# A change to a kernel

A Trainium2 kernel in Tile. Each change is traced through the code before it is run; then its result is given, and at the end why.

## The kernel

This version passes the check below. Parts that the changes do not touch are left out, as marked.

~~~python
import struct
from contextlib import ExitStack
import concourse.bass as bass
import concourse.tile as tile
from concourse import mybir
from concourse.bass import ds
from concourse.masks import make_identity
from concourse._compat import with_exitstack
F32 = mybir.dt.float32
BF16 = mybir.dt.bfloat16
I32 = mybir.dt.int32
U16 = mybir.dt.uint16
# ... lines 13 to 20 left out
P = 128
# ... lines 22 to 43 left out
):
    nc = tc.nc
    N, C = x.shape
# ... lines 47 to 56 left out
    NB = -(-N // P)
# ... lines 58 to 72 left out
    TW = H * D2
# ... lines 74 to 118 left out
    nc.vector.tensor_scalar(iota_p128, iota_p, float(P), None, op0=ALU.add)
# ... lines 120 to 162 left out
    with ExitStack() as edges:
# ... lines 164 to 177 left out
        nc.vector.tensor_scalar(iota_ps, iota_r, float(P), None, op0=ALU.add)
# ... lines 179 to 181 left out
        gpool = pre.enter_context(tc.tile_pool(name="projg", bufs=3))
        def early(t, fn, *args):
            at((t - TG) / TS, 0, fn, *args)
# ... lines 185 to 216 left out
        def make_keys():
# ... lines 218 to 223 left out
        def deal_keys():
# ... lines 225 to 231 left out
        def exchange_dealt(o):
            for pk, c0, n in dealt:
                v = pk[:, :n].rearrange("p (n s) -> p n s", s=2)
                w = o[:, c0:c0 + n].rearrange("p (n s) -> p n s", s=2)
                nc.vector.tensor_copy(w[:, :, 1], v[:, :, 1])
                nc.vector.tensor_tensor(w[:, :, 0], v[:, :, 0], w[:, :, 1], op=ALU.min)
                nc.vector.tensor_tensor(w[:, :, 1], v[:, :, 0], w[:, :, 1], op=ALU.max)
        def exchange(v, o, d, flip):
            g = 2 * d
            n = ES // g * g
            pairs, stays = [], []
            if n:
                a4 = v[:, :n].rearrange("p (n s d) -> p n s d", s=2, d=d)
                b4 = o[:, :n].rearrange("p (n s d) -> p n s d", s=2, d=d)
                hi = [t[:, :, 1, ::-1] if flip else t[:, :, 1, :] for t in (a4, b4)]
                pairs.append((a4[:, :, 0, :], hi[0], b4[:, :, 0, :], hi[1]))
            r = ES - n
            if r > d:
                lo0, lo1 = (n + g - r, n + d) if flip else (n, n + r - d)
                hi = [t[:, n + d:n + r] for t in (v, o)]
                if flip:
                    hi = [t[:, ::-1] for t in hi]
                pairs.append((v[:, lo0:lo1], hi[0], o[:, lo0:lo1], hi[1]))
                stays = [(n, lo0), (lo1, n + d)]
            elif r:
                stays = [(n, ES)]
            for lo, hi, olo, ohi in pairs:
                nc.vector.tensor_tensor(olo, lo, hi, op=ALU.min)
                nc.vector.tensor_tensor(ohi, lo, hi, op=ALU.max)
            for c0, c1 in stays:
                if c1 > c0:
                    nc.vector.tensor_copy(o[:, c0:c1], v[:, c0:c1])
        steps = []
        half = 1
        while half < ES:
            d, flip = half, True
            while d:
                steps.append((d, flip))
                d, flip = d // 2, False
            half *= 2
        bufs = [None] + [keyb if i % 2 == 0 else keya[:, :ES] for i in range(len(steps))]
        by_row = flat[:P * KS].rearrange("(p c) -> p c", c=KS)
        def keep_gaps():
            nc.sync.dma_start(out=by_row[:, :HK], in_=filler[:, :HK])
            nc.sync.dma_start(out=by_row[:, HK + ES:], in_=filler[:, HK:])
        def keep_keys():
            nc.sync.dma_start(out=by_row[:, HK:HK + ES], in_=bufs[-1].bitcast(I32))
        def first_window():
            few = sp.tile([P, HK], F32, name="few")
            n = sp.tile([P, 1], F32, name="few_n")
            nc.vector.tensor_scalar(few, bufs[-1][:, :HK], of_bits(0x40000000 + (HOT << 8)), None,
                                    op0=ALU.is_lt, op1=ALU.add, accum_out=n)
            nc.vector.tensor_add(first_f[:, 0:1], first_f[:, 0:1], n)
            nc.vector.tensor_copy(first[:, 0:1], first_f[:, 0:1])
        sq = sp.tile([P, KC, H], F32, name="sq")
        tops = sp.tile([P, H], F32, name="tops")
        top = sp.tile([P, 1], F32, name="top")
        low = sp.tile([P, 2], F32, name="low")
        z_bias = sp.tile([P, 2, H], F32, name="z_bias")
        junk2 = sp.tile([P, D], F32, name="junk2")
        def center():
            p_m = ps2.tile([P, 512], F32, name="pm")[:, :HC].rearrange("p (h c) -> p h c", h=H)
            w = [w_sb[:, k, :].rearrange("p (h c) -> p h c", h=H)[:, :, :D] for k in range(KC)]
            for k in range(KC):
                nc.tensor.matmul(p_m, mean_of, w[k], start=(k == 0), stop=(k == KC - 1))
            for k in range(KC):
                nc.vector.tensor_sub(w[k], w[k], p_m)
        def columns(k):
            for h in range(H):
                v = bias[:, h * D:(h + 1) * D] if k == KC else w_sb[:, k, h * D2:h * D2 + D]
                for j, av in ((0, a_bc[:, D:]), (1, a_bc[:, :D])):
                    o = z_bias[:, j, h:h + 1] if k == KC else w_sb[:, k, (D, SE)[j] + h:(D, SE)[j] + h + 1]
                    nc.vector.scalar_tensor_tensor(junk2, v, 1.0, av, op0=ALU.mult, op1=ALU.mult, accum_out=o)
        def bound():
            nc.vector.tensor_mul(sq, w_sb[:, :, D:D2], w_sb[:, :, D:D2])
            p_sq = ps2.tile([P, 512], F32, name="pm")
            for k in range(KC):
                nc.tensor.matmul(p_sq[:, :H], ones_sq, sq[:, k, :], start=(k == 0), stop=(k == KC - 1))
            nc.scalar.activation(tops, p_sq[:, :H], AF.Sqrt, scale=1.001 * C)
        def bias_terms():
            nc.vector.tensor_reduce(top, tops, AX.X, ALU.max)
            nc.vector.tensor_scalar(low[:, 0:1], top, -1.0, None, op0=ALU.mult)
            nc.vector.tensor_scalar(low[:, 1:2], top, -SLOPE, None, op0=ALU.mult)
# ... lines 315 to 328 stand in the diff
                b = b0 + nf
                nc.sync.dma_start(out=xg[:rows_of(b), nf, :], in_=x[b * P:b * P + rows_of(b), :])
            if nf:
                nc.sync.dma_start(out=xg[:, :nf], in_=x[b0 * P:(b0 + nf) * P, :].rearrange("(t p) c -> p t c", p=P))
        def chunk(name, b):
            return node[name, b - b % CH][:, b % CH, :]
        def stats(b):
            st = wp.tile([P, 6], F32, name="st")
            nc.vector.bn_stats(st, chunk("xs", b))
            nc.vector.bn_aggr(mv[:, b, :], st)
        sums_x = sp.tile([P, NB], F32, name="sums_x")
        def act_sum(b):
            junk = wp.tile([P, C], F32, name="junka", bufs=1)
            nc.scalar.activation(junk, chunk("xs", b), AF.Identity, accum_out=sums_x[:, b:b + 1])
        def act_mean(b, n):
            nc.scalar.mul(mv[:, b:b + n, 0], sums_x[:, b:b + n], 1.0 / C)
            nc.scalar.mul(sums_x[:, b:b + n], sums_x[:, b:b + n], -(C ** -1.5))
        def act_var(b):
            junk = wp.tile([P, C], F32, name="junka", bufs=1)
            nc.scalar.activation(junk, chunk("xs", b), AF.Square, scale=C ** -0.5,
                                 bias=sums_x[:, b:b + 1], accum_out=mv[:, b, 1:2])
        def scales(b0, b1):
            n = b1 - b0
            r = rs[:, b0:b1]
            ve = sp.tile([P, NB], F32, name="n1ve")[:, :n]
            gi = sp.tile([P, NB], I32, name="n1gi")[:, :n]
            sq = sp.tile([P, NB], F32, name="n1sq")[:, :n]
            g = gi.bitcast(F32)
            yield nc.vector.tensor_scalar(ve, mv[:, b0:b1, 1], EPS, None, op0=ALU.add)
            yield nc.vector.tensor_single_scalar(gi, ve.bitcast(I32), 1, op=ALU.logical_shift_right)
            yield nc.vector.tensor_scalar(gi, gi, -1.0, float(0x5F375A00), op0=ALU.mult, op1=ALU.add)
            for it in range(3):
                yield nc.vector.tensor_mul(sq, g, g)
                yield nc.vector.scalar_tensor_tensor(sq, sq, -0.5, ve, op0=ALU.mult, op1=ALU.mult)
                yield nc.vector.scalar_tensor_tensor(r if it == 2 else g, sq, 1.5, g,
# ... lines 364 to 370 stand in the diff
            xT = node["xT", b] = wp.tile([P, KC * P], F32, name="xT")
            nc.scalar.copy(xT, node.pop(("pT", b))[:, :KC * P])
        def n_project(b):
            pW = node["pW", b] = pff.tile([P, 512], F32, name="pf")
            xT = node.pop(("xT", b))
            for k in range(KC):
                nc.tensor.matmul(pW[:, :TW], xT[:, k * P:(k + 1) * P], w_sb[:, k, :],
                                 start=(k == 0), stop=(k == KC - 1))
        def n_row(b):
            if b % CH == 0:
                node["tb", b] = gpool.tile([P, CH, TW], F32, name="tb")
            nc.scalar.activation(chunk("tb", b), node.pop(("pW", b))[:, :TW], AF.Identity, scale=rs[:, b:b + 1])
        def n_store(b0):
            n = min(NB, b0 + CH) - b0
            tb = node["tb", b0][:, :n]
            nc.scalar.copy(z_all[:, b0:b0 + n, :], tb[:, :, SE:])
            nc.scalar.activation(tb[:, :, SE:], tb[:, :, D:D2], AF.Exp, scale=SLOPE, bias=low[:, 1:2])
            nc.scalar.activation(tb[:, :, D:D2], tb[:, :, D:D2], AF.Exp, bias=low[:, 0:1])
            r = rows_of(b0 + n - 1)
            nf = n if r == P else n - 1
            if nf:
                nc.scalar.dma_start(out=table[b0 * P:(b0 + nf) * P, :].rearrange("(t p) c -> p t c", p=P), in_=tb[:, :nf])
            if nf < n:
                nc.scalar.dma_start(out=table[(b0 + nf) * P:(b0 + nf) * P + r, :], in_=tb[:r, nf, :])
        fac = sp.tile([P, NB, 2, H], F32, name="fac")
        facf = fac.rearrange("p b a h -> p b (a h)")
        def node_factors():
            nc.vector.tensor_add(z_all, z_all, z_bias[:, 0].unsqueeze(1).to_broadcast([P, NB, H]))
            nc.vector.tensor_scalar(fac[:, :, 0, :], z_all, 1.0 - SLOPE, 0.0, op0=ALU.mult, op1=ALU.min)
            nc.vector.tensor_scalar(fac[:, :, 1, :], z_all, SLOPE - 1.0, 0.0, op0=ALU.mult, op1=ALU.min)
            nc.scalar.activation(facf, facf, AF.Exp)
        def node_rows():
            pr = ps2.tile([P, 512], F32, name="pm")
            rows = sp.tile([P, 2, P], F32, name="rows")
            v = fac.rearrange("p b a h -> p (b a h)")
            for i, c0 in enumerate(range(0, NB * 2 * H, P)):
                n = min(P, NB * 2 * H - c0)
                nc.tensor.transpose(pr[:n, i * P:(i + 1) * P], v[:, c0:c0 + n], ident)
                nc.scalar.copy(rows[:n, i, :], pr[:n, i * P:(i + 1) * P])
                nc.sync.dma_start(out=terms[c0:c0 + n, :], in_=rows[:n, i, :])
        def load_hot():
            nc.sync.dma_start(out=hot_x, in_=table[:HOT, :].rearrange("(g p) c -> p g c", p=P))
        def hot_terms():
            for g in range(HB):
                nc.vector.tensor_copy(hot_e[:, g], hot_x[:, g, :].rearrange("p (a c) -> p a c", a=2)[:, :, D:])
            nc.vector.memset(hot_x[:, :, D:D2], 1.0)
        def node_terms():
            for i in range(3):
                nc.vector.tensor_copy(src_term[:, :, :, i], facf)
                if i < 2:
                    nc.vector.tensor_sub(facf, facf, src_term[:, :, :, i])
        early(0.08, center)
# ... lines 423 to 437 stand in the diff
        early(t + 1.02, keep_keys)
        early(t + 1.03, first_window)
        for h in range(2):
# ... lines 441 to 473 stand in the diff
        early(70, load_hot)
        early(76, hot_terms)
        def weights():
            pre.close()
            wts = edges.enter_context(tc.tile_pool(name="wts", bufs=1))
            wt["w1"] = wts.tile([P, KC, HID], F32, name="w1_sb")
            nc.sync.dma_start(out=wt["w1"], in_=W1.rearrange("(k p) f -> p k f", p=P))
            wt["b1"] = wts.tile([P, KH], F32, name="b1_sb")
            wt["wg"] = wts.tile([P, KH, G], F32, name="wg_sb")
            nc.vector.memset(wt["wg"], 0.0)
            with nc.allow_non_contiguous_dma(reason="small loads"):
                nc.sync.dma_start(out=wt["b1"], in_=b1.rearrange("(j p) -> p j", p=P))
                nc.sync.dma_start(out=wt["wg"][:, :, :NX], in_=Wg.rearrange("(j p) e -> p j e", p=P))
            wt["bg"] = wts.tile([P, NX], F32, name="bg_bc")
            nc.sync.dma_start(out=wt["bg"], in_=bg.partition_broadcast(P))
            wt["wd"] = wts.tile([P, NX * KH * C], F32, name="wd_sb")
            wt["fold"] = wts.tile([P, NX], F32, name="fold")
            nc.vector.memset(wt["fold"], 0.0)
            for g in range(4):
                nc.vector.tensor_add(wt["fold"], wt["fold"], ident[:, g * G:g * G + NX])
        def expert_weights(e):
            wdv = wt["wd"].rearrange("p (e j c) -> p e j c", e=NX, c=C)
            nc.sync.dma_start(out=wdv[:, e], in_=Wd[e].rearrange("(j p) c -> p j c", p=P))
        def expert_bias():
            wt["v"] = hT.rearrange("p j t -> p (j t)")[:3, :NX * C]
            nc.sync.dma_start(out=wt["v"], in_=bd.rearrange("e c -> (e c)").partition_broadcast(3))
        wt = {}
        at(1, 80, weights)
        at(1, 81, expert_bias)
        at(3, 81, lambda: thirds(bd3, wt["v"], fw, "bd_p"))
        for e in range(NX):
            at(3 + 3 * e, 80, expert_weights, e)
        for e in range(NX + 1):
            at(26 + 12 * (NX - e), 80, lambda e=e: nc.sync.dma_start(out=by_expert[e * CAP:e * CAP + P, :], in_=empty))
        win, kept, rows, own, sums, res = {}, {}, {}, {}, {}, {}
        def window(b):
            win[b] = kp.tile([P, WIN], I32, name="win")
            seen["latest"] = "win"
            nc.gpsimd.indirect_dma_start(
                out=win[b], out_offset=None, in_=keys[:, :],
                in_offset=bass.IndirectOffsetOnAxis(ap=first[:, b:b + 1], axis=1))
        def measure(b):
            w = win[b].bitcast(F32)
            mine = kp.tile([P, WIN - HK], F32, name="mine")
            mark = 0x40000000 + ((b + 1) << 21)
            c1 = cnt[:, b:b + 1]
            c2 = kp.tile([P, 1], F32, name="c2")
            nc.vector.tensor_scalar(mine, w[:, HK:], of_bits(mark), None, op0=ALU.is_lt, op1=ALU.add, accum_out=c1)
            nc.vector.tensor_scalar(mine, w[:, HK:], of_bits(mark + (HOT << 8)), None,
                                    op0=ALU.is_lt, op1=ALU.add, accum_out=c2)
            nc.vector.tensor_scalar(c2, c2, c1, float(HK), op0=ALU.subtract, op1=ALU.min)
            nc.vector.scalar_tensor_tensor(first_f[:, b + 1:b + 2], c1, first_f[:, b:b + 1], c2,
                                           op0=ALU.add, op1=ALU.add)
            nc.vector.tensor_copy(first[:, b + 1:b + 2], first_f[:, b + 1:b + 2])
            over = kp.tile([P, 1], BF16, name="over")
            nc.vector.tensor_scalar(over, c1, float(-ND), 0.0, op0=ALU.add, op1=ALU.max)
            dsti = kp.tile([P, T], I32, name="dsti", bufs=5)
            nc.vector.tensor_scalar(dsti[:, :ND], win[b][:, HK:HK + ND], 8, 0x1FFF,
                                    op0=ALU.logical_shift_right, op1=ALU.bitwise_and)
            kept[b] = {"over": over, "dsti": dsti}
        def prefix(b):
            p_o = kept[b]["po"] = pff.tile([P, 512], F32, name="pf")[:, :3]
            over = kept[b].pop("over")
            for i, m in enumerate((before_bf, ones_bf, upto_bf)):
                nc.tensor.matmul(p_o[:, i:i + 1], m, over, start=True, stop=True)
        def prefix_out(b):
            nc.scalar.copy(late[:, b, :], kept[b].pop("po"))
            rest = kept[b]["rest"] = kp.tile([P, NR + 1], F32, name="rest")
            nc.scalar.copy(rest[:, NR:], late[:, b, 0:1])
        def split(b):
            w = win.pop(b)
            rest_i = kp.tile([P, NR], I32, name="rest_i")
            nc.vector.tensor_single_scalar(rest_i, w[:, HK + ND:], 0x1FFFFF, op=ALU.bitwise_and)
            nc.vector.tensor_scalar(kept[b]["rest"][:, :NR], rest_i, float(1 << 21), None, op0=ALU.add)
            pick = kp.tile([P, NS], F32, name="pick", bufs=1)
            nc.vector.tensor_scalar(pick, iota_s, late[:, b, 0:1], None, op0=ALU.is_ge)
            nc.vector.scalar_tensor_tensor(pick, iota_s, late[:, b, 2:3], pick, op0=ALU.is_lt, op1=ALU.mult)
            place_i = kp.tile([P, HK + ND], I32, name="place_i")
            nc.vector.tensor_single_scalar(place_i, w[:, :HK + ND], 255, op=ALU.bitwise_and)
            loc = kp.tile([P, T], F32, name="loc", bufs=5)
# ... lines 554 to 754 left out
        def turn(xns):
            pT = pff.tile([P, 512], F32, name="pf")
            for k in range(KC):
                for i, xn in enumerate(xns):
# ... lines 759 to 774 left out
        def g_norm(k):
# ... lines 776 to 778 left out
            rsqrt(fw, rr[:, :nb, C + 3], mom[:, :nb, 1], "n2")
# ... lines 780 to 805 left out
        def g_fold(k):
            lgT = res[k].pop("lgT")
            pl = res[k]["pl"] = pff.tile([P, 512], F32, name="pf")
            for n, _ in enumerate(blocks_of(k)):
# ... lines 810 to 825 left out
        def g_choose(k):
# ... lines 827 to 844 left out
            for b0, b1, rr in ((0, nb - 1, P), (nb - 1, nb, r)) if r < P else ((0, nb, P),):
                if b1 > b0:
                    nc.vector.tensor_tensor(oh[:rr, b0:b1], ordb[:rr, b0:b1], mxb[:rr, b0:b1], op=ALU.is_equal)
# ... lines 848 to 965 left out
            py = res[k]["py", i] = pff.tile([P, 512], F32, name="pf")
# ... lines 967 to 981 left out
            nc.vector.scalar_tensor_tensor(y, res[k].pop(("py", i))[:, :C], sr[:, HID + C:HID + C + 1],
                                           sr[:, HID:HID + C], op0=ALU.mult, op1=ALU.add)
# ... lines 984 to 1127 left out
):
    nc = tc.nc
    N, C = x.shape
# ... lines 1131 to 1140 left out
    NB = -(-N // P)
# ... lines 1142 to 1146 left out
    TW = H * DA + H
# ... lines 1148 to 1179 left out
    def norm_of(pool, stats_in, rows, name):
        st = pool.tile([P, len(stats_in), 6], F32, name=name + "st")
        for i, v in enumerate(stats_in):
# ... lines 1183 to 1189 left out
    with ExitStack() as sort:
# ... lines 1191 to 1215 left out
        before = sp.tile([P, P], F32, name="before")
        nc.vector.tensor_scalar(before, iota_r, iota_p, None, op0=ALU.is_gt)
# ... lines 1218 to 1222 left out
        for k in range(NBLK):
            c0, c1 = cuts[k], cuts[k + 1]
            for b in range(NBP):
                eq = sw.tile([P, c1 - c0], BF16, name="eq1")
                nc.vector.tensor_scalar(eq, blk[:, c0:c1], float(b), None, op0=ALU.is_equal,
# ... lines 1228 to 1242 left out
        nc.tensor.matmul(p_pre, before, row, start=True, stop=True)
# ... lines 1244 to 1264 left out
        for t0 in range(0, NT, 512):
            t1 = min(NT, t0 + 512)
            p_map = sps.tile([1, t1 - t0], F32, name="p_map")
            nc.tensor.matmul(p_map, ones[:NB, :1], past[:NB, t0:t1], start=True, stop=True)
            nc.vector.tensor_copy(tile_blk[:, t0:t1], p_map)
# ... lines 1270 to 1272 left out
        for k in range(NBLK):
            c0, c1 = cuts[k], cuts[k + 1]
            for b in range(NBP):
                eq = sw.tile([P, c1 - c0], BF16, name="eq2")
                nc.vector.tensor_scalar(eq, blk[:, c0:c1], float(b), None, op0=ALU.is_equal)
                run = sw.tile([P, c1 - c0], F32, name="run")
                nc.vector.tensor_tensor_scan(run, eq, eq, base[:, k, b:b + 1],
                                             op0=ALU.add, op1=ALU.max)
                nc.vector.copy_predicated(slot[:, c0:c1], eq.bitcast(U16), run)
            s_i = sw.tile([P, c1 - c0], I32, name="s_i")
            nc.vector.tensor_scalar(s_i, slot[:, c0:c1], -1.0, None, op0=ALU.add)
            t_i = sw.tile([P, c1 - c0], I32, name="t_i")
            nc.vector.tensor_single_scalar(t_i, s_i, 7, op=ALU.arith_shift_right)
            nc.vector.tensor_single_scalar(s_i, s_i, P - 1, op=ALU.bitwise_and)
            nc.vector.scalar_tensor_tensor(addr[:, c0:c1], s_i, float(NT), t_i,
                                           op0=ALU.mult, op1=ALU.add)
            for c in range(c0, c1):
# ... lines 1290 to 1305 left out
        for b in range(NB):
# ... lines 1307 to 1309 left out
            mv, rs = norm_of(wp, [xt[:r]], r, "n1")
# ... lines 1311 to 1352 left out
    with ExitStack() as edges:
# ... lines 1354 to 1359 left out
        def scores(t0):
            wg = gp.tile([P, G, TW], F32, name="wg")
            for g in range(G):
                nc.gpsimd.indirect_dma_start(
                    out=wg[:, g, :], out_offset=None, in_=table[:, :],
                    in_offset=bass.IndirectOffsetOnAxis(ap=rec[:, t0 + g, 1:2], axis=0))
            p_src = ps1.tile([P, G, P], F32, name="p_src")
            p_t = ps1.tile([P, G, H, P], F32, name="p_t")
            for g in range(G):
                nc.tensor.transpose(p_src[:, g, :], loc[:, t0 + g:t0 + g + 1].to_broadcast([P, P]), ident)
# ... lines 1370 to 1380 left out
            _, blk_of = nc.values_load_multi_w_load_instructions(
                tile_blk[0:1, t0:t0 + G], engines=[DVE], min_val=0, max_val=NB,
# ... lines 1383 to 1403 left out
            return t0, wg, blk_of, keep, p_sm
        def weigh(t0, wg, blk_of, keep, p_sm):
# ... lines 1406 to 1413 left out
            for g in range(G):
                hot = ep.tile([P, H, P], F32, name="hot", bufs=4)
                p_ag = ps4.tile([P, H, DA], F32, name="p_ag")
                for h in range(H):
                    nc.vector.tensor_scalar(hot[:, h, :], iota_r, loc[:, t0 + g:t0 + g + 1],
# ... lines 1419 to 1430 left out
        for t0 in range(G, NT + G, G):
            if weighed:
                add_up(*weighed)
            now, scored = scored, scores(t0) if t0 < NT else None
            weighed = weigh(*now)
        add_up(*weighed)
    with ExitStack() as fin:
        fp = fin.enter_context(tc.tile_pool(name="g_fin", bufs=4))
        for b in range(NB):
# ... lines 1440 to 1455 left out
            mv, rs = norm_of(fp, [av[:, h, :D] for h in range(H)], r, "n2")
            nc.vector.tensor_copy(norm2[:r, b, 0:1], mv[:r, 0:1])
            nc.vector.tensor_copy(norm2[:r, b, 1:2], rs[:r])
    with ExitStack() as ffn:
# ... lines 1460 to 1467 left out
        for b0 in range(0, NB, 4):
            bs = range(b0, min(NB, b0 + 4))
# ... lines 1470 to 1480 left out
            for k in range(KC):
                pT = q1.tile([P, 4 * P], F32, name="pT2")
                for i, r in enumerate(rows):
# ... lines 1484 to 1497 left out
            for i, r in enumerate(rows):
# ... lines 1499 to 1521 left out
            for i, (b, r) in enumerate(zip(bs, rows)):
# ... lines 1523 to 1533 left out
                    py = q2.tile([P, 2, C], F32, name="py")
# ... lines 1535 to 1544 left out
def kernel(**inputs):
# ... lines 1546 to 1552 left out
    for name in _INS:
        a = _np.ascontiguousarray(inputs[name])
        arrays[f"in_{name}_dram"] = a
        args.append(nc.dram_tensor(f"in_{name}_dram", a.shape, _mybir.dt.from_np(a.dtype), kind="ExternalInput").ap())
    for i, (shape, dtype) in enumerate(_OUTS):
        dt = _mybir.dt.from_np(_np.dtype(dtype))
        args.append(nc.dram_tensor(f"out_{i}_dram", shape, dt, kind="ExternalOutput").ap())
# ... lines 1560 to 1564 left out
~~~

## The check

Each version is built for the chip and then run in the instruction-level simulator with its race detector on. The run must end, and the outputs must be finite and agree with the reference within bounds. A version can fail by a data race, a semaphore race, a deadlock, NaN or inf, wrong values, a read of memory that it has not written, or a refusal by the build. The simulator fills memory that was never written with NaN and refuses most reads of bytes that still belong to an earlier tile. Tile gives a tile its slot at its first write; tiles of one tag take their slots in the order in which the code first writes them, while other ready work may be reordered; a deadlock over slots is found when the kernel is built. The race detector takes semaphore waits and drains, with what follows from them, as order. Queue order serves between TensorE's matmuls and transposes, except in the row-tile case below; on another engine it does not order a compute instruction's write after an earlier compute instruction's read, whatever the distance. It also counts as data races, when nothing orders them, two engines on one PSUM bank and 32-partition quadrant, reads included; two matmuls from different row tiles of one tiling mode into one bank and quadrant; and two Pool instructions in which different Q7 cores both read or both write the same 16 partitions, the cores being counted from each operand's start partition. A wait on an engine's compute instruction covers its earlier compute instructions. Most reads of SBUF or PSUM bytes last written under another tensor's name are refused, padding included.

## Change 1, to the kernel above

~~~diff
--- before.py
+++ after.py
@@ -315,14 +315,14 @@
             nc.vector.tensor_add(z_bias[:, 0], z_bias[:, 0], z_bias[:, 1])
             nc.vector.tensor_scalar(z_bias[:, 0], z_bias[:, 0], top, None, op0=ALU.add)
             nc.vector.tensor_scalar(bad[:, 2:3], top, SPREAD / 2, None, op0=ALU.is_gt)
-        CH, ACT_ST = 4, 16
+        CH, ACT_ST, SHARED = 4, 16, 12
         z_all = sp.tile([P, NB, H], F32, name="z_all")
         mv = sp.tile([P, NB, 2], F32, name="mv")
         rs = sp.tile([P, NB], F32, name="rs")
         node = {}
         def load_x(name, b0):
             n = min(NB, b0 + CH) - b0
-            xg = node[name, b0] = gpool.tile([P, CH, C], F32, name=name, bufs={"xs": 4, "xg": 3}[name])
+            xg = node[name, b0] = gpool.tile([P, CH, C], F32, name=name, bufs={"xs": 5, "xg": 3}[name])
             nf = n if rows_of(b0 + n - 1) == P else n - 1
             if nf < n:
                 nc.gpsimd.memset(xg[:, nf:n], 0.0)
@@ -364,7 +364,7 @@
                                                      op0=ALU.add, op1=ALU.mult)
         def n_turn(b):
             pT = node["pT", b] = ps2.tile([P, 512], F32, name="pm")
-            xg = chunk("xg", b)
+            xg = chunk("xs" if b < SHARED else "xg", b)
             for k in range(KC):
                 nc.tensor.transpose(pT[:, k * P:(k + 1) * P], xg[:, k * P:(k + 1) * P], ident)
         def n_turned(b):
@@ -423,15 +423,15 @@
         for k in range(KC):
             early(0.1, columns, k)
         early(0.2, bound)
+        early(0.25, make_keys)
         early(0.3, columns, KC)
-        early(9.1, bias_terms)
-        early(10, make_keys)
+        early(0.32, bias_terms)
         early(7, keep_gaps)
-        NODE, XN0 = 1.6, 10.5
+        NODE, XN0 = 1.6, 9.0
         for i, (d, flip) in enumerate(steps):
-            t = 17 + 2.2 * i if i < 15 else 50 + 1.02 * (i - 15)
+            t = 11 + 1.7 * i if i < 18 else 41.6 + 1.02 * (i - 18)
             if i == 0:
-                early(10.1, deal_keys)
+                early(0.4, deal_keys)
                 early(t, exchange_dealt, bufs[1])
             else:
                 early(t, exchange, bufs[i], bufs[i + 1], d, flip)
@@ -441,33 +441,34 @@
             early(60 + h, lambda h=h: nc.sync.dma_start(out=empty[:, h * RD // 2:(h + 1) * RD // 2], in_=blank))
         when = {}
         n1, n2, n4 = 8, 20, NB - 1 - ACT_ST
-        for b in [*range(n4), NB - 1]:
-            when[b] = 9.6 + 0.56 * b if b < n1 else 17 + 0.9 * (min(b, n4) - n1)
+        for b in [*range(n1, n4), NB - 1]:
+            when[b] = 11.1 + 1.1 * (min(b, n4) - n1)
             early(when[b], stats, b)
-        for j, b in enumerate(range(n4, NB - 1)):
-            t = 11 + 2.4 * j
-            when[b] = t
-            early(t, act_sum, b)
-            c = b % CH
-            if c == CH - 1:
-                early(t + 0.1, act_mean, b - c, CH)
-            early(11 + 2.4 * (j - c + CH) + 0.7 + 2.4 * c, act_var, b)
+        for f0, f1, t0, step in ((0, n1, 8.0, 0.7), (n4, NB - 1, 14, 2.2)):
+            for j, b in enumerate(range(f0, f1)):
+                t = t0 + step * j
+                when[b] = t
+                early(t, act_sum, b)
+                c = b % CH
+                if c == CH - 1:
+                    early(t + 0.1, act_mean, b - c, CH)
+                early(t0 + step * (j - c + CH) + (0.2 if f1 == n1 else 0.7) + (0.1 if f1 == n1 else step) * c, act_var, b)
         for b0 in range(0, NB, CH):
             early(max(0.05 + 0.001 * b0, when[b0] - 9), load_x, "xs", b0)
-        for c0, c1, t in ((0, n1, 14.2), (n1, n2, 27.1), (n2, n4, 39.5), (n4, NB, 60)):
+        for c0, c1, t in ((0, n1, 14.2), (n1, n2, 25), (n2, n4, 39.5), (n4, NB, 57)):
             todo = scales(c0, c1)
             for i in range(12):
                 early(t + (0.02 if c0 == 0 else 0.12) * i, next, todo, None)
         for b in range(NB):
             t = XN0 + NODE * b
-            if b % CH == 0:
+            if b % CH == 0 and b >= SHARED:
                 early(max(0.06, t - 12), load_x, "xg", b)
             early(t + 1.0, n_turn, b)
             early(t + 2.2, n_turned, b)
             early(t + 3.4, n_project, b)
-            early(t + 6.0, n_row, b)
+            early(t + 6.4, n_row, b)
             if b % CH == CH - 1 or b == NB - 1:
-                early(t + 6.1, n_store, b - b % CH)
+                early(t + 6.5, n_store, b - b % CH)
         early(TG - 0.8, node_factors)
         early(TG - 0.6, node_rows)
         early(TG - 0.5, node_terms)
~~~

### Trace

1. Hunks in order.
 - Constants: `SHARED = 12`; tag "xs" in `gpool` goes from 4 slots to 5.
 - `n_turn`: reads `chunk("xs", b)` for b < 12, otherwise "xg".
 - Schedule: `make_keys` 10 to 0.25, `bias_terms` 9.1 to 0.32, `deal_keys` 10.1 to 0.4; `XN0` 10.5 to 9.0; the sort steps get new times.
 - Statistics: blocks 0..7 move from `stats` to `act_sum`/`act_mean`/`act_var`; scale groups move to 25 and 57.
 - Node pipeline: no "xg" load for b < 12; `n_row` at t+6.4, `n_store` at t+6.5.

2. NB has to be found, since the value of N is not printed. `act_mean(b - c, CH)` needs n4 = NB-17 to be a multiple of 4, or unsummed columns would be read. In the old code the group from n4 is scaled at 60 to 61.32, and `n_row(n4)` stands at 16.5+1.6*n4, which must be later: n4 ≥ 29. The old `stats(n4-1)` at 17+0.9*(n4-9) must precede 39.5: n4 ≤ 34. So n4 = 32 and NB = 49.

3. Question: are the variances emitted before the scales that read them?
 - Blocks 0..7: `act_sum` at 8.0+0.7j. Chunk 0 ends at 10.1, its mean is at 10.2, its variances at 11.0 to 11.3. Chunk 4: sums 10.8 to 12.9, mean 13.0, variances 13.8 to 14.1. `scales(0, 8)` starts at 14.2 and ends at 14.42; `n_row(0)` is at 15.4.
 - Blocks 8..19: `stats(19)` is at 11.1+1.1*11 = 23.2, scales 25 to 26.32, `n_row(8)` at 28.2.
 - Blocks 20..31: `stats(31)` at 36.4, scales 39.5 to 40.82, `n_row(20)` at 47.4.
 - Blocks 32..48: the last sum is at 47 and its mean at 47.1; that chunk's variances run 49.9 to 56.5. `stats(48)` is at 37.5. Scales 57 to 58.32, `n_row(32)` at 66.6.
 Every producer is traced before its consumer, so Tile sees the dependencies.

4. Values of the ScalarE variance. `act_mean` leaves sums_x = -sum*C^-1.5, and `act_var` squares x*C^-0.5 + that, i.e. (x - mean)/sqrt(C), summed into `mv[:, b, 1:2]`. That is the population variance, as for the 16 blocks already handled this way. `act_mean` writes only columns b..b+3 of sums_x, so chunks 0 and 4 do not touch the later ones. Bias and accumulator are [P,1] fp32 operands, which the Trainium skill allows ScalarE.

5. Does "xs" hold the same data that "xg" held for b < 12? `load_x` fills either tag from `x[b0 * P:...]` with the same rearrangement, and chunks 0, 4 and 8 are full blocks. `node["xs", b0]` is never popped by `chunk`, and `act_sum`/`act_var` write only `junk` and statistics. The transposes read intact input.

6. Are the chunks loaded before the first read is traced? Load times: chunk 0 at 0.05, 4 at 1.8, 8 at 2.1, 32 at 5, 12 at 6.5, 16 at 10.9, 36 at 13.8, 20 at 15.3, 24 at 19.7, 40 at 22.6, 28 at 24.1, 48 at 28.5, 44 at 31.4. First readers of chunks 0 and 8: `act_sum(0)` at 8 and `stats(8)` at 11.1; their first turns are `n_turn(0)` at 10 and `n_turn(8)` at 22.8. The first "xg" chunk is 12, loaded at 16.2, turned at 29.2; the guard `b >= SHARED` agrees with the selection `b < SHARED`, and 12 is a chunk boundary.

7. Question: can five slots lock? The first five tiles are 0, 4, 8, 32, 12. Taking slots strictly in turn, 16 follows 0, 36 follows 4, 20 follows 8, 24 follows 32, 40 follows 12, 28 follows 16, 48 follows 36, 44 follows 20.
 - Chunk 0's last reader is `n_turn(3)`. Through pm, xT and pf it can wait, among the rows, only for those before 3, whose rs needs chunks 0 and 4, both resident.
 - Chunk 8's last reader is `n_turn(11)`. Through the same tags it may need `n_row(8)`, hence `stats(19)`, hence chunks 8, 12, 16. Chunk 16 needs only chunk 0's release, so through these data and slot waits nothing comes back to chunk 20.
 - Chunk 24 follows 32, released by `act_var(35)`, which depends on chunk 32 alone.
 - Rows 20..31 need chunks 20, 24, 28, none of them shared. Rows 32 on need 32..48, whose predecessors (4, 12, 20, 36) are released by turns up to 7 and by statistics.
 No arrow points backwards; with a free pool instead of strict turns the waits are only shorter. Load 16 may stand waiting on SyncE from 10.9 to about 14.8, but what `n_turn(3)` needs was loaded before it.

8. Tags pf, xT, tb: their tiles are still first written in block order. `n_row` to `n_store` keeps a gap of 0.1, so the fourth row of a chunk is traced before its store.

9. Moved early work. `bias_terms` at 0.32 reads `tops` from `bound` (0.2) and `z_bias` from `columns(KC)` (0.3); both precede it. `low` is then written long before the first `n_store` at 20.3. `deal_keys` at 0.4 follows `make_keys` at 0.25 and precedes `exchange_dealt` at 11. The bodies of `make_keys` and `deal_keys`, and the loads feeding them, are in omitted lines, so a producer traced after 0.25 cannot be excluded.

10. Sort steps: i = 17 at 39.9, i = 18 at 41.6, rising throughout; `keep_keys` and `first_window` are relative to the last t. The ping-pong list `bufs` is unchanged. `keep_gaps` at 7 writes columns other than `keep_keys` does.

11. End of the phase: the last store is at 9.0+76.8+6.5 = 92.3, earlier than the old 93.4, so `node_factors` at TG-0.8 still follows z_all. `load_hot` at 70 comes later relative to the hot rows' stores than before.

12. Space: one more "xs" slot costs 4*C*4 bytes per partition, 4 KiB if C is 256. The pool totals are left out and no sum can be formed.

13. Weighing: the printed lines give no fault. The riskiest new access is `n_turn` reading "xs" while later chunks want the slots; it is closed by `bufs={"xs": 5, "xg": 3}[name]` with the order in step 7. What remains is the omitted inputs of `make_keys` and the unseen SBUF total. The forecast is that the check will pass.

Verdict before the run: it passes the check (chance of passing: 77 in 100).

### Result

The version passed the check.

## Why change 1 passed

A near version read memory that it had not written, or went out of bounds:

~~~text
RuntimeError: Attempt to read data for sbuf tensor mv_191 (id: 46) accessed memory that's partially uninitialized
~~~

From that version to this one:

~~~diff
--- before.py
+++ after.py
@@ -456,5 +456,5 @@
         for b0 in range(0, NB, CH):
             early(max(0.05 + 0.001 * b0, when[b0] - 9), load_x, "xs", b0)
-        for c0, c1, t in ((0, n1, 14.2), (n1, n2, 25), (n2, n4, 39.5), (n4, NB, 56)):
+        for c0, c1, t in ((0, n1, 14.2), (n1, n2, 25), (n2, n4, 39.5), (n4, NB, 57)):
             todo = scales(c0, c1)
             for i in range(12):
~~~

The deciding place is the last statistics group. Its first scales instruction, `tensor_scalar(ve, mv[:, b0:b1, 1], EPS, ...)`, reads variance columns 32 to 48, taking NB = 49 and n4 = 32 as inferred, since the NB input is not printed. Column 47 is written last, by `act_var(47)` at 14+2.2*16+0.7+2.2*3 = 56.5.

The passing line `(n4, NB, 57)` places the read 0.5 later, so Tile, which derives dependencies from the traced order, records the read after the write and waits.

The near version has 56. The `ve` read is then traced before `act_var(47)`. `act_var(46)`, at 54.3, already stands before it, so column 47 is the one unwritten variance. That fits "sbuf tensor mv_191 ... partially uninitialized"; the message names the tensor but not the column, so the column is likely rather than shown. The deciding rule is read-after-write in traced order: the times come from the code, the refusal of unwritten bytes from the message. The base kernel was protected by 60 against a last variance at 57.3.

The other groups clear too: 14.1 before 14.2, 23.2 before 25, 36.4 before 39.5. The five "xs" slots held in the run.

On a chip. No chip run of this version is shown, and a pass in the simulator leaves that open.

The trace in hindsight. The forecast was right. Step 3 decided it: its 56.5 for the last variance against scales at 57 is exactly the margin that the near version removes. One sentence of step 7 is false: `act_var(35)`, at 30.1, does not depend on chunk 32 alone. Its "junka" tile has `bufs=1` and takes the slot after those of `act_sum(36)` to `act_sum(39)`, traced at 22.8 to 29.4, which read chunk 36, whose own slot, in the strict turns of step 7, waits for `n_turn(7)`. By slots and data alone that chain ends in chunks 0, 4 and 32, which are among the first five, so it adds no cycle, and the pass leaves the step's conclusion standing. The times, the slot successions and the 49-block inference of step 2 recount correctly. The inputs of `make_keys` and `deal_keys` in step 9 and the space total in step 12 rested on left-out lines; the pass settles both for this build and the simulator. Step 7 reasoned about slot waits without the printed buffer counts of pm, xT and pf; the pass shows no deadlock found. Step 13 named the shared "xs" reads as riskiest, while the near run shows the 0.5 margin to be the thinner place.

To carry over. When statistics and their consumer are given emission times by formula, compute the last producer's time, here the last `act_var` of the last chunk, and compare it with the first consumer's time for every group.
